# A change to a kernel

A Trainium2 kernel in Tile. Each change is traced through the code before it is run; then its result is given, and at the end why.

## The inputs

From the reference program:

~~~python
kernel_name = 'mk_cond_seq_d1_seqx_r2_a9e13e'
_drawn_inputs = setup_inputs
def setup_inputs(seed: int=0):
    np.random.seed(seed)
    _w = jnp.asarray
    def _rec_inputs():
        import jax
        import jax.numpy as jnp
        _rk = jax.random.key(seed)
        x = 7.22e-05 + 1 * jax.random.normal(jax.random.fold_in(_rk, 1), (2, 2048, 512), jnp.float32)
        _lenS = 2048 - jax.random.randint(jax.random.fold_in(_rk, 7), (2,), 0, max(1, 2048 // 4) + 1, jnp.int32)
        _lenS2 = 2048 - jax.random.randint(jax.random.fold_in(_rk, 8), (2,), 0, max(1, 2048 // 4) + 1, jnp.int32)
        cond_1024 = 0.0061147 + 1.02565 * jax.random.normal(jax.random.fold_in(_rk, 11), (2, 512), jnp.float32)
        return (x, cond_1024)
    x, cond_1024 = _rec_inputs()
    def _L0_cond_setup():
        import jax, jax.numpy as jnp
        import numpy as np
        DIM = 512
        FF_MULT = 2
        EPS = 1e-06
        def _ln(x):
            mu = jnp.mean(x, axis=-1, keepdims=True)
            var = jnp.mean(jnp.square(x - mu), axis=-1, keepdims=True)
            return (x - mu) * jax.lax.rsqrt(var + EPS)
        key = jax.random.key(seed)
        ks = jax.random.split(key, 12)
        b, n, d = (4, 1024, DIM)
        h = FF_MULT * d
        s = lambda fan_in: 1.0 / np.sqrt(fan_in)
        return {'x': jax.random.normal(ks[0], (b, n, d), jnp.float32), 't': jax.random.normal(ks[1], (b, d), jnp.float32), 'ada_w': jax.random.normal(ks[2], (d, 6 * d), jnp.float32) * s(d), 'ada_b': jnp.zeros((6 * d,), jnp.float32), 'ssm_w1': jax.random.normal(ks[3], (d, d), jnp.float32) * s(d), 'ssm_b1': jnp.zeros((d,), jnp.float32), 'ssm_w2': jax.random.normal(ks[4], (d, d), jnp.float32) * s(d), 'ssm_b2': jnp.zeros((d,), jnp.float32), 'ff_w1': jax.random.normal(ks[5], (d, h), jnp.float32) * s(d), 'ff_b1': jnp.zeros((h,), jnp.float32), 'ff_w2': jax.random.normal(ks[6], (h, d), jnp.float32) * s(h), 'ff_b2': jnp.zeros((d,), jnp.float32)}
    _L0_cond_all = _L0_cond_setup()
    _L0_cond_in = {k: v for k, v in _L0_cond_all.items() if k in ('ada_w', 'ada_b', 'ssm_w1', 'ssm_b1', 'ssm_w2', 'ssm_b2', 'ff_w1', 'ff_b1', 'ff_w2', 'ff_b2')}
    del _L0_cond_all
    return {'x': x, 'cond_1024': cond_1024, 'L0_cond_ada_w': _L0_cond_in['ada_w'], 'L0_cond_ada_b': _L0_cond_in['ada_b'], 'L0_cond_ssm_w1': _L0_cond_in['ssm_w1'], 'L0_cond_ssm_b1': _L0_cond_in['ssm_b1'], 'L0_cond_ssm_w2': _L0_cond_in['ssm_w2'], 'L0_cond_ssm_b2': _L0_cond_in['ssm_b2'], 'L0_cond_ff_w1': _L0_cond_in['ff_w1'], 'L0_cond_ff_b1': _L0_cond_in['ff_b1'], 'L0_cond_ff_w2': _L0_cond_in['ff_w2'], 'L0_cond_ff_b2': _L0_cond_in['ff_b2']}
def setup_inputs(seed=0):
    import zlib
    import numpy as np
    out = dict(_drawn_inputs(seed))
    spreads = {'L0_cond_ada_b': (0.0, 0.1),
     'L0_cond_ssm_b1': (0.0, 0.1),
     'L0_cond_ssm_b2': (0.0, 0.1),
     'L0_cond_ff_b1': (0.0, 0.1),
     'L0_cond_ff_b2': (0.0, 0.1)}
    factors = {}
    for name, (base, spread) in spreads.items():
        noise = np.random.default_rng([zlib.crc32(name.encode()), seed]).standard_normal(out[name].shape)
        drawn = base * np.exp(spread * noise) if base else spread * noise
        out[name] = jnp.asarray(drawn.astype(out[name].dtype))
    for name, factor in factors.items():
        out[name] = (out[name] * factor).astype(out[name].dtype)
    return out
~~~

## The kernel

This version passes the check below.

~~~python
from contextlib import ExitStack
import concourse.bass as bass
import concourse.tile as tile
from concourse import mybir
from concourse._compat import with_exitstack
from concourse.masks import make_identity
F32 = mybir.dt.float32
AF = mybir.ActivationFunctionType
ALU = mybir.AluOpType
EPS = 1e-06
@with_exitstack
def kernel_body(
    ctx: ExitStack,
    tc: tile.TileContext,
    x: bass.AP,
    cond: bass.AP,
    ada_w: bass.AP,
    ada_b: bass.AP,
    w1: bass.AP,
    b1: bass.AP,
    w2: bass.AP,
    b2: bass.AP,
    fw1: bass.AP,
    fb1: bass.AP,
    fw2: bass.AP,
    fb2: bass.AP,
    out: bass.AP,
):
    nc = tc.nc
    P = 128
    B, N, D = x.shape
    H = fw1.shape[1]
    KD = D // P
    KH = H // P
    C = 4
    TB = C * P
    HT = TB // 2
    NBLK = B * N // TB
    PER_B = N // TB
    NADA = ada_w.shape[1] // D
    const = ctx.enter_context(tc.tile_pool(name="const", bufs=1))
    big = ctx.enter_context(tc.tile_pool(name="big", bufs=8))
    sums = ctx.enter_context(tc.tile_pool(name="sums", bufs=5))
    work = ctx.enter_context(tc.tile_pool(name="work", bufs=1))
    small = ctx.enter_context(tc.tile_pool(name="small", bufs=3))
    ps_t = ctx.enter_context(tc.tile_pool(name="ps_t", bufs=2, space=bass.MemoryType.PSUM))
    ps_g = ctx.enter_context(tc.tile_pool(name="ps_g", bufs=2, space=bass.MemoryType.PSUM))
    ctx.enter_context(tc.manual_schedule())
    x_blk = x.flatten_outer_dims().rearrange("(i p c) d -> i p c d", p=P, c=C)
    out_blk = out.flatten_outer_dims().rearrange("(i p c) d -> i p c d", p=P, c=C)
    G = 32
    IDLE = 5
    R_COND, R_ADA = 0, B * KD
    R_B1 = R_ADA + NADA * KD
    R_FB1 = R_B1 + KD
    ROWS = R_FB1 + KH
    def big_tile(name):
        return big.tile([P, KD, D], F32, tag="big", name=name)
    xs = {}
    def load_x(i, pieces=1):
        xs[i] = big_tile(f"x_{i}")
        for s in range(pieces):
            c = slice(s * C // pieces, (s + 1) * C // pieces)
            nc.sync.dma_start(out=xs[i][:, c, :], in_=x_blk[i][:, c, :])
    ada = {}
    def load_ada(g):
        ada[g] = big_tile(f"ada_{g}")
        nc.sync.dma_start(
            out=ada[g], in_=ada_w[:, g * D : (g + 1) * D].rearrange("(k p) n -> p k n", p=P)
        )
    def load_w(name, w, t=None):
        if t is None:
            t = const.tile([P, w.shape[0] // P, w.shape[1]], F32, tag=name, name=name)
        nc.sync.dma_start(out=t, in_=w.rearrange("(k p) n -> p k n", p=P))
        return t
    def load_row(t, row):
        nc.sync.dma_start(out=t, in_=row.unsqueeze(0).to_broadcast([P, D]))
        return t
    rows = const.tile([ROWS, P], F32, tag="rows", name="rows")
    nc.scalar.dma_start(out=rows[R_COND:R_ADA, :], in_=cond.rearrange("b (k p) -> (b k) p", p=P))
    nc.scalar.dma_start(out=rows[R_ADA:R_B1, :], in_=ada_b.rearrange("(k p) -> k p", p=P))
    nc.scalar.dma_start(out=rows[R_B1:R_FB1, :], in_=b1.rearrange("(k p) -> k p", p=P))
    nc.scalar.dma_start(out=rows[R_FB1:ROWS, :], in_=fb1.rearrange("(k p) -> k p", p=P))
    ident = const.tile([P, P], F32, tag="ident", name="ident")
    make_identity(nc, ident)
    load_x(0, 2)
    load_ada(0)
    load_ada(1)
    w1_sb = load_w("w1", w1)
    load_ada(2)
    brows = big_tile("brows")
    nc.gpsimd.memset(brows[:, :2, :], 0.0)
    for n, g in enumerate((2, 5)):
        nc.scalar.dma_start(
            out=brows[:B, n, :], in_=ada_b[g * D : (g + 1) * D].unsqueeze(0).to_broadcast([B, D])
        )
    w2_sb = load_w("w2", w2)
    load_x(1)
    b2_bc = work.tile([P, D], F32, tag="gb", name="gb2_0", bufs=2)
    load_row(b2_bc, b2)
    load_ada(3)
    load_ada(4)
    fw1_sb = load_w("fw1", fw1)
    def ada_rows(g, bias):
        pa = ps_g.tile([P, D], F32, tag="x", name=f"pada_{g}")
        for k in range(KD):
            nc.tensor.matmul(
                pa[k * G : (k + 1) * G, :],
                silu[:, k, :],
                ada[g][:, k, :],
                start=True,
                stop=True,
                tile_position=(0, k * G),
            )
        t = work.tile([P, D], F32, tag="tmp", name=f"adarows_{g}", bufs=4)
        nc.vector.tensor_tensor(t, pa, bias, ALU.add)
        return t
    mods = {}
    def modulation(g0, part):
        g = g0 + part
        pa = ps_g.tile([P, D], F32, tag="x", name=f"pada_{g}")
        w = ada[g].rearrange("p k (n m q) -> p k m n q", n=KD, q=G)
        for k in range(KD):
            for m in range(P // G):
                nc.tensor.matmul(
                    pa[m * G : (m + 1) * G, :P],
                    silu[:, k, :],
                    w[:, k, m],
                    start=(k == 0),
                    stop=(k == KD - 1),
                    tile_position=(0, m * G),
                    skip_group_check=True,
                )
        turned = work.tile([P, KD, G], F32, tag="turned", name=f"turned_{g}", bufs=2)
        nc.vector.transpose(turned.rearrange("p n q -> p (n q)"), pa[:, :P])
        m = const.tile([P, KD, B], F32, tag=f"mod_{g0}_{part}", name=f"mod_{g0}_{part}")
        bias = colsT[:, R_ADA + g * KD : R_ADA + (g + 1) * KD]
        nc.vector.tensor_tensor(m, turned[:, :, :B], bias.unsqueeze(2).to_broadcast([P, KD, B]), ALU.add)
        mods[g0, part] = m
    gate = {}
    def gates(g, b, sums_g):
        pg = ps_t.tile([P, D], F32, tag="t", name=f"pgate_{g}_{b}")
        nc.tensor.matmul(pg, pick_bc[:, b, :], sums_g, start=True, stop=True)
        gate[g, b] = pg
        if b:
            gate[g, b] = work.tile([P, D], F32, tag="gate", name=f"gate_{g}_{b}", bufs=2)
            nc.scalar.activation(gate[g, b], pg, AF.Identity)
    def quarters(lo, hi, a, b):
        return {"11": lo[:, :, a], "12": hi[:, :, a], "21": lo[:, :, b], "22": hi[:, :, b]}
    def sums_of_first(q, s, eng):
        return [
            lambda: eng.tensor_tensor(s[1], q["11"], q["21"], ALU.subtract),
            lambda: eng.tensor_tensor(q["21"], q["21"], q["22"], ALU.add),
            lambda: eng.tensor_tensor(s[0], q["21"], q["11"], ALU.subtract),
            lambda: eng.tensor_tensor(s[2], q["12"], s[0], ALU.subtract),
        ]
    def sums_of_second(q, s, eng, last=None):
        last = last or eng
        return [
            lambda: eng.tensor_tensor(s[1], q["22"], q["12"], ALU.subtract),
            lambda: eng.tensor_tensor(q["12"], q["12"], q["11"], ALU.subtract),
            lambda: eng.tensor_tensor(s[0], q["22"], q["12"], ALU.subtract),
            lambda: last.tensor_tensor(s[2], q["21"], s[0], ALU.subtract),
        ]
    def first_operands(q, s):
        return {"P1": q["11"], "P2": q["12"], "P3": s[2], "P4": q["22"], "P5": q["21"], "P6": s[0], "P7": s[1]}
    def second_operands(q, s):
        return {"P1": q["11"], "P2": q["21"], "P3": q["22"], "P4": s[2], "P5": q["12"], "P6": s[0], "P7": s[1]}
    def thirds(t):
        return [t[:, j] for j in range(3)]
    def weight_of_first(name, w_sb):
        K, M = w_sb.shape[1], w_sb.shape[2]
        s = thirds(const.tile([P, 3, K // 2, M // 2], F32, tag=f"{name}_s", name=f"{name}_s"))
        lo, hi = w_sb[:, : K // 2, :], w_sb[:, K // 2 :, :]
        q = quarters(lo, hi, slice(0, M // 2), slice(M // 2, M))
        return first_operands(q, s), sums_of_first(q, s, nc.gpsimd)
    w2_s, fw2_s = [
        const.tile([P, 3, w.shape[0] // P // 2, D // 2], F32, tag=f"{n}_s", name=f"{n}_s")
        for n, w in (("w2", w2), ("fw2", fw2))
    ]
    def weight_of_second(w_sb, s, gt, engs):
        K = w_sb.shape[1]
        def fold(k):
            engs[k % len(engs)].tensor_tensor(w_sb[:, k, :], w_sb[:, k, :], gt, ALU.mult)
        ops = [lambda k=k: fold(k) for k in range(K)]
        lo, hi = w_sb[:, : K // 2, :], w_sb[:, K // 2 :, :]
        q = {
            "11": lo[:, :, : D // 2],
            "12": lo[:, :, D // 2 :],
            "21": hi[:, :, : D // 2],
            "22": hi[:, :, D // 2 :],
        }
        s = thirds(s)
        return second_operands(q, s), ops + sums_of_second(q, s, nc.gpsimd)
    Q = P // C
    ORDER = ("P1", "P2", "P6", "P5", "P7", "P3", "P4")
    BANK = {"P1": "y", "P6": "y", "P7": "y", "P4": "y", "P2": "x", "P5": "v", "P3": "v"}
    def group(name, kdim, lhs, rhs, after, hooks, parted=(), order=ORDER):
        ps = {}
        for p in order:
            b = BANK[p]
            fresh = b not in ps
            apart = p in parted
            if fresh:
                ps[b] = [
                    ps_g.tile([P, 2, HT], F32, tag=b, name=f"p{b}_{name}_{n}") for n in range(1 + apart)
                ]
            for j in range(2):
                for k in range(kdim):
                    nc.tensor.matmul(
                        ps[b][j * apart][:, j, :],
                        lhs(p, j, k),
                        rhs(p, j, k),
                        start=(fresh and j * (not apart) == 0 and k == 0),
                        stop=(p in ("P2", "P3", "P4") and k == kdim - 1),
                        skip_group_check=True,
                    )
                if apart:
                    after(p, {b: ps[b][j]}, slice(j, j + 1))
            if not apart:
                after(p, {b: ps[b][0]}, slice(0, 2))
            for op in hooks.get(p, ()):
                op()
    def hook(hooks, places, ops):
        for n, op in enumerate(ops):
            hooks.setdefault(places[min(n, len(places) - 1)], []).append(op)
    def tmp(name):
        return work.tile([P, 2, HT], F32, tag="tmp", name=name, bufs=4)
    class Norm:
        def __init__(self, i, which):
            self.i, self.which, self.name = i, which, f"{which}_{i}"
            self.xn = {}
        def stats(self):
            n = self.name
            self.mv = small.tile([P, C, nc.vector.BN_AGGR_DIM], F32, tag="mv", name=f"mv{n}")
            def op(c):
                st = small.tile([P, nc.vector.BN_STATS_DIM], F32, tag="st", name=f"st{n}_{c}")
                nc.vector.bn_stats(st, xs[self.i][:, c, :])
                nc.vector.bn_aggr(self.mv[:, c, :], st)
            return [lambda c=c: op(c) for c in range(C)]
        def scales(self, on_dve=False):
            n, v = self.name, nc.gpsimd
            ve = small.tile([P, C], F32, tag="ve", name=f"ve{n}")
            v.tensor_scalar(ve, self.mv[:, :, 1], EPS, None, ALU.add)
            r = small.tile([P, C], F32, tag="r", name=f"r{n}")
            v.tensor_tensor(r, ve, minus_half, ALU.pow)
            e = small.tile([P, C], F32, tag="e", name=f"e{n}")
            self.rstd = small.tile([P, C], F32, tag="rstd", name=f"rstd{n}")
            self.nmr = small.tile([P, C], F32, tag="nmr", name=f"nmr{n}")
            if on_dve:
                v = nc.vector
                v.tensor_tensor(e, r, ve, ALU.mult)
                v.scalar_tensor_tensor(e, e, -0.5, r, ALU.mult, ALU.mult)
                v.scalar_tensor_tensor(self.rstd, e, 1.5, r, ALU.add, ALU.mult)
                v.scalar_tensor_tensor(self.nmr, self.mv[:, :, 0], -1.0, self.rstd, ALU.mult, ALU.mult)
                return
            v.tensor_tensor(e, r, r, ALU.mult)
            v.tensor_tensor(e, e, ve, ALU.mult)
            v.tensor_scalar(e, e, -0.5, 1.5, ALU.mult, ALU.add)
            v.tensor_tensor(self.rstd, r, e, ALU.mult)
            v.tensor_tensor(self.nmr, self.mv[:, :, 0], self.rstd, ALU.mult)
            v.tensor_scalar(self.nmr, self.nmr, -1.0, None, ALU.mult)
        def blocks(self):
            return work.tile([P, C, KD, C, Q], F32, tag="blocks", name=f"blocks{self.name}")
        def normal(self, c, eng=None, on_pe=False):
            if c == 0:
                self.nT = big_tile(f"nT{self.name}")
                self.xn = self.blocks().rearrange("p m k c q -> p m (k c q)") if on_pe else self.nT
            t = self.xn[:, c, :]
            x_c = xs[self.i][:, c, :]
            if eng is None:
                nc.scalar.activation(
                    t, x_c, AF.Identity, bias=self.nmr[:, c : c + 1], scale=self.rstd[:, c : c + 1]
                )
            else:
                eng.tensor_scalar(
                    t, x_c, self.rstd[:, c : c + 1], self.nmr[:, c : c + 1], ALU.mult, ALU.add
                )
        def turn(self, c):
            if c == 0:
                self.bl = self.blocks()
            nc.vector.transpose(
                self.bl[:, :, :, c, :].rearrange("p m k q -> p k m q"),
                self.nT[:, c, :].rearrange("p (k m q) -> p k m q", k=KD, m=C),
            )
        def move(self):
            for a in range(C):
                for m in range(C):
                    nc.sync.dma_start(
                        out=self.nT[m * Q : (m + 1) * Q, a, :],
                        in_=self.bl[a * Q : (a + 1) * Q, m].rearrange("p k c q -> p (k c q)"),
                    )
        def transpose(self, k, pt=None):
            if pt is None:
                pt = ps_t.tile([P, TB], F32, tag="t", name=f"pt{self.name}_{k}")
            for c in range(C):
                nc.tensor.transpose(
                    pt[:, c * P : (c + 1) * P], self.xn[:, c, k * P : (k + 1) * P], ident
                )
            return pt
        def modulate(self, k, pt=None, eng=None):
            b = self.i // PER_B
            g0 = 0 if self.which == 1 else 3
            shift, scale = [mods[g0, part][:, k, b : b + 1] for part in range(2)]
            dst = self.nT.rearrange("p a (k c q) -> p a k c q", k=KD, c=C)[:, :, k]
            src = dst if pt is None else pt.rearrange("p (c a q) -> p a c q", c=C, a=C)
            if pt is None:
                dst = src = self.nT[:, :, k * P : (k + 1) * P]
            if eng is None:
                nc.scalar.activation(dst, src, AF.Identity, bias=shift, scale=scale)
            else:
                eng.tensor_scalar(dst, src, scale, shift, ALU.mult, ALU.add)
        def turned(self, on_dve=()):
            return [
                lambda k=k: self.modulate(k, self.transpose(k), nc.vector if k in on_dve else None)
                for k in range(KD)
            ]
        def moved(self):
            return [lambda k=k: self.modulate(k) for k in range(KD)]
        def summed(self, eng, last=None):
            s = thirds(sums.tile([P, 3, C, KD // 2, HT // C], F32, tag="s", name=f"nS{self.name}"))
            h = self.nT.rearrange("p a (k h r) -> p a k h r", k=KD, h=2)
            lo, hi = h[:, :, : KD // 2], h[:, :, KD // 2 :]
            q = {
                "11": lo[:, :, :, 0],
                "12": lo[:, :, :, 1],
                "21": hi[:, :, :, 0],
                "22": hi[:, :, :, 1],
            }
            self.ops = second_operands(q, s)
            return sums_of_second(q, s, eng, last)
    def hidden(name, rhs, wops, bT, func, lo, hi, g, hooks, order=ORDER):
        m0 = 2 * g
        half = bT.shape[1] // 2
        tmps = {}
        def bias(r):
            cols = bT[:, r * half + m0 : r * half + m0 + 2]
            return cols.unsqueeze(2).to_broadcast([P, 2, HT])
        def act(dst, src, col):
            nc.scalar.activation(dst[:, m0 : m0 + 2, col * HT : (col + 1) * HT], src, func)
        def after(p, ps, _):
            if p == "P1":
                tmps["s1"] = tmp(f"s1{name}")
                nc.vector.tensor_tensor(tmps["s1"], ps["y"], bias(0), ALU.add)
            elif p == "P2":
                nc.vector.tensor_tensor(tmps["s1"], ps["x"], tmps["s1"], ALU.add)
                act(lo, tmps["s1"], 0)
            elif p == "P6":
                tmps["u2"] = tmp(f"u2{name}")
                nc.vector.tensor_tensor(tmps["u2"], ps["y"], bias(0), ALU.add)
            elif p == "P5":
                tmps["s5"] = tmp(f"s5{name}")
                nc.vector.tensor_tensor(tmps["s5"], ps["v"], bias(1), ALU.add)
            elif p == "P7":
                nc.vector.tensor_tensor(tmps["s5"], ps["y"], tmps["s5"], ALU.add)
                act(hi, tmps["s5"], 1)
            elif p == "P3":
                nc.vector.tensor_tensor(tmps["u2"], ps["v"], tmps["u2"], ALU.add)
                act(lo, tmps["u2"], 1)
            else:
                for j in range(2):
                    nc.scalar.activation(
                        hi[:, m0 + j, :HT], ps["y"][:, j, :], func, bias=bT[:, half + m0 + j : half + m0 + j + 1]
                    )
        group(
            name,
            KD // 2,
            lambda p, j, k: wops[p][:, k, (m0 + j) * P : (m0 + j + 1) * P],
            lambda p, j, k: rhs[p][:, :, k, :].rearrange("p a (c q) -> p c a q", q=Q),
            after,
            hooks,
            order=order,
        )
    def residual(name, i, hops, wops, kdim, hooks, last=False, order=ORDER):
        xt = xs[i]
        F = D // 2
        q = {
            "11": xt[:, 0:2, :F],
            "12": xt[:, 0:2, F:],
            "21": xt[:, 2:4, :F],
            "22": xt[:, 2:4, F:],
        }
        dest = {"P1": "11", "P2": "11", "P6": "12", "P5": "22", "P7": "22", "P3": "12", "P4": "21"}
        def after(p, ps, js):
            d = q[dest[p]][:, js]
            nc.vector.tensor_tensor(d, ps[BANK[p]][:, js], d, ALU.add)
            if last and p in ("P7", "P4"):
                s = slice(2 + js.start, 2 + js.stop)
                f = slice(F, D) if p == "P7" else slice(0, F)
                nc.sync.dma_start(out=out_blk[i][:, s, f], in_=xt[:, s, f])
        parted = ("P1", "P6", "P7", "P4") if last else ()
        group(name, kdim, hops, lambda p, j, k: wops[p][:, k, :], after, hooks, parted, order)
    def biases(i, gb):
        return [
            lambda c=c: nc.gpsimd.tensor_tensor(xs[i][:, c, :], xs[i][:, c, :], gb, ALU.add)
            for c in range(C)
        ]
    def gate_bias(gt, row, name):
        t = work.tile([P, D], F32, tag="gb", name=name, bufs=2)
        load_row(t, row)
        nc.gpsimd.tensor_tensor(t, gt, t, ALU.mult)
        return t
    def store(i, half):
        s = slice(half * C // 2, (half + 1) * C // 2)
        nc.sync.dma_start(out=out_blk[i][:, s, :], in_=xs[i][:, s, :])
    class First:
        def __init__(self, i, rhs, hooks, order=ORDER):
            hA = big_tile(f"hA_{i}")
            self.i, self.lo, self.hi = i, hA[:, : KD // 2, :], hA[:, KD // 2 :, :]
            hidden(f"hA_{i}", rhs, w1_ops, b1T, AF.Gelu, self.lo, self.hi, 0, hooks, order)
        def summed(self, eng):
            s = thirds(sums.tile([P, 3, KD // 2, HT], F32, tag="s", name=f"hSA_{self.i}"))
            q = quarters(self.lo, self.hi, slice(0, HT), slice(HT, TB))
            self.ops = first_operands(q, s)
            return sums_of_first(q, s, eng)
        def __call__(self, p, j, k):
            return self.ops[p][:, k, j * P : (j + 1) * P]
    class Second:
        def __init__(self, i):
            self.i, self.lo, self.hi = i, big_tile(f"hClo_{i}"), big_tile(f"hChi_{i}")
            self.parts = {}
        def group(self, g, rhs, hooks):
            hidden(f"hC_{self.i}_{g}", rhs, fw1_ops, fb1T, AF.Gelu_apprx_tanh, self.lo, self.hi, g, hooks)
        def summed(self, g, eng):
            s = thirds(sums.tile([P, 3, 2, HT], F32, tag="s", name=f"hSC_{self.i}_{g}"))
            r = slice(2 * g, 2 * g + 2)
            q = quarters(self.lo[:, r, :], self.hi[:, r, :], slice(0, HT), slice(HT, TB))
            self.parts[g] = first_operands(q, s)
            return sums_of_first(q, s, eng)
        def __call__(self, p, j, k):
            return self.parts[k // 2][p][:, k % 2, j * P : (j + 1) * P]
    def run(ops):
        for op in ops:
            op()
    EARLY, ALL = ("P1", "P2", "P6", "P5", "P7"), ORDER
    FIRST = ("P1", "P2", "P5", "P6", "P7", "P3", "P4")
    n1 = {0: Norm(0, 1), 1: Norm(1, 1)}
    minus_half = const.tile([P, C], F32, tag="minus_half", name="minus_half")
    nc.gpsimd.memset(minus_half, -0.5)
    silu = const.tile([P, KD, G], F32, tag="silu", name="silu")
    nc.gpsimd.memset(silu, 0.0)
    unread = small.tile([P, C], F32, tag="unread", name="unread", bufs=1)
    nc.scalar.activation(unread, minus_half, AF.Silu)
    colsT = const.tile([P, ROWS], F32, tag="colsT", name="colsT")
    pt = ps_t.tile([P, 512], F32, tag="t", name="rowsT")
    b1T = colsT[:, R_B1:R_FB1]
    fb1T = colsT[:, R_FB1:ROWS]
    idle = ps_g.tile([P, C, P], F32, tag="v", name="idle")
    for n in range(IDLE):
        if n == IDLE - 1:
            nc.tensor.transpose(pt[:, :ROWS], rows, ident[:ROWS, :ROWS])
        nc.tensor.matmul(
            idle, ident, ident.unsqueeze(1).to_broadcast([P, C, P]), start=True, stop=True
        )
    run(n1[0].stats())
    nc.vector.tensor_copy(colsT, pt[:, :ROWS])
    nc.scalar.activation(
        silu[:, :, :B].rearrange("p k b -> p b k"),
        colsT[:, R_COND:R_ADA].rearrange("p (b k) -> p b k", b=B),
        AF.Silu,
    )
    for g in (1, 4):
        rows_g = colsT[:, R_ADA + g * KD : R_ADA + (g + 1) * KD]
        nc.vector.tensor_scalar(rows_g, rows_g, 1.0, None, ALU.add)
    pick = const.tile([P, B], F32, tag="pick", name="pick")
    nc.vector.tensor_reduce(
        pick,
        ident.rearrange("p (k q) -> p q k", q=G)[:, :B, :],
        axis=mybir.AxisListType.X,
        op=ALU.add,
    )
    pick_bc = const.tile([P, B, P], F32, tag="pick_bc", name="pick_bc")
    nc.vector.tensor_copy(pick_bc, pick.unsqueeze(2).to_broadcast([P, B, P]))
    n1[0].scales(on_dve=True)
    w1_ops, w1_sums = weight_of_first("w1", w1_sb)
    run(w1_sums)
    modulation(0, 0)
    for c in range(C):
        n1[0].normal(c, nc.vector if c % 2 else None, on_pe=True)
    modulation(0, 1)
    pts = {}
    def transposed(k):
        pts[k] = n1[0].transpose(k, ps_g.tile([P, TB], F32, tag="yv"[k % 2], name=f"pt1_0_{k}"))
    for k in range(KD):
        transposed(k)
    for k in range(KD):
        n1[0].modulate(k, pts[k], nc.vector if k % 2 else None)
    n1_sums = n1[0].summed(nc.vector)
    run(n1_sums[:2])
    load_ada(5)
    fw2_sb = load_w("fw2", fw2)
    gb, hA = {2: b2_bc}, {}
    found = {}
    def ssm_gate():
        gates(2, 0, found["rows"])
        found["w2"] = weight_of_second(w2_sb, w2_s, gate[2, 0], (nc.vector,))
        nc.vector.tensor_tensor(b2_bc, gate[2, 0], b2_bc, ALU.mult)
    def fold2(lo, hi):
        return [lambda k=k: found["w2"][1][k]() for k in range(lo, hi)]
    hooks = {}
    hook(hooks, ("P1",), n1_sums[2:3])
    hook(hooks, ("P2",), [lambda: found.update(rows=ada_rows(2, brows[:, 0, :]))] + n1_sums[3:])
    st = n1[1].stats()
    hook(hooks, ("P5",), [ssm_gate] + biases(0, b2_bc) + fold2(0, 2))
    hook(hooks, ("P6",), [lambda: gates(2, 1, found["rows"])] + fold2(2, 7))
    hook(hooks, ("P7",), st[:2])
    hook(hooks, ("P3",), st[2:])
    hA[0] = First(0, n1[0].ops, hooks, FIRST)
    w2_ops = found["w2"][0]
    hA_sums = hA[0].summed(nc.vector)
    hooks = {}
    hook(hooks, ("P1",), [n1[1].scales] + fold2(7, 8) + hA_sums[:2])
    hook(hooks, ("P2",), hA_sums[2:] + [lambda: modulation(3, 0)])
    hook(hooks, ("P2",), [lambda c=c: n1[1].normal(c, on_pe=True) for c in range(C)])
    hook(hooks, ("P6",), [lambda: modulation(3, 1)])
    hook(hooks, ("P7", "P3", "P4"), n1[1].turned())
    n2 = {0: Norm(0, 2)}
    st = n2[0].stats()
    hook(hooks, ("P3",), st[:2])
    residual("oA_0", 0, hA[0], w2_ops, KD // 2, hooks, order=FIRST)
    fw1_ops, fw1_sums = weight_of_first("fw1", fw1_sb)
    run(fw1_sums)
    run(n1[1].summed(nc.vector))
    hooks = {}
    hook(hooks, ("P1",), st[2:] + [n2[0].scales])
    hook(hooks, ("P2",), [lambda c=c: n2[0].normal(c, on_pe=True) for c in range(C)])
    hook(hooks, ("P2",), biases(1, gb[2]))
    hook(hooks, ("P6",), [lambda: found.update(rows=ada_rows(5, brows[:, 1, :]))])
    hook(hooks, ("P3", "P3", "P4", "P4"), n2[0].turned((1, 3)))
    hA[1] = First(1, n1[1].ops, hooks, FIRST)
    def ff_gate():
        for b in reversed(range(B)):
            gates(5, b, found["rows"])
        found["fw2"] = weight_of_second(fw2_sb, fw2_s, gate[5, 0], (nc.vector,))
    n2_sums = n2[0].summed(nc.vector, nc.gpsimd)
    run(n2_sums[:2])
    fb2_bc = work.tile([P, D], F32, tag="gb", name="gb5_0", bufs=2)
    load_row(fb2_bc, fb2)
    load_x(2)
    gb[5] = fb2_bc
    def fold5(lo, hi):
        return [lambda k=k: found["fw2"][1][k]() for k in range(lo, hi)]
    def gb5_0():
        nc.vector.tensor_tensor(fb2_bc, gate[5, 0], fb2_bc, ALU.mult)
    first_hooks = {}
    hook(first_hooks, ("P1",), [ff_gate])
    hook(first_hooks, ("P1", "P2"), n2_sums[2:])
    hook(first_hooks, ("P6", "P5", "P7", "P3"), fold5(0, 4))
    fold = None
    for i in range(NBLK):
        nxt, nx2, last = i + 1 < NBLK, i + 2 < NBLK, i + 1 == NBLK
        if nx2:
            n1[i + 2] = Norm(i + 2, 1)
        hooks = {} if i else first_hooks
        if nxt:
            hook(hooks, EARLY if i else ("P2",), hA[i + 1].summed(nc.gpsimd))
        if nx2:
            hook(hooks, ("P2", "P3", "P4"), n1[i + 2].stats())
        if fold:
            hook(hooks, ("P5", "P7"), fold[:2])
        hC = Second(i)
        hC.group(0, n2[i].ops, hooks)
        def second_group(hooks):
            if nx2:
                hook(hooks, ("P1",), [n1[i + 2].scales])
                hook(hooks, EARLY, [lambda c=c: n1[i + 2].normal(c) for c in range(C)])
                hook(hooks, ("P7", "P3", "P3", "P4"), [lambda c=c: n1[i + 2].turn(c) for c in range(C)])
                hook(hooks, ("P4",), [n1[i + 2].move])
            if i == 0:
                hook(hooks, ("P1", "P2", "P6", "P5"), fold5(4, 8))
                hook(hooks, ("P7",), fold5(8, 12) + [gb5_0] + biases(0, gb[5]))
            if fold:
                hook(hooks, EARLY, fold[2:6])
            hC.group(1, n2[i].ops, hooks)
        def ssm_residual(hooks):
            if nx2:
                hook(hooks, ("P7",), n1[i + 2].moved())
            if fold:
                hook(hooks, EARLY, fold[6:8])
                hook(hooks, ("P7",), fold[8:])
            n2[i + 1] = Norm(i + 1, 2)
            hook(hooks, ("P3", "P4"), n2[i + 1].stats())
            residual(f"oA_{i + 1}", i + 1, hA[i + 1], w2_ops, KD // 2, hooks)
        def norm_2(hooks, turns, then):
            hook(hooks, ("P1",), [n2[i + 1].scales] + [lambda c=c: n2[i + 1].normal(c) for c in range(C)])
            hook(hooks, turns, [lambda c=c: n2[i + 1].turn(c) for c in range(C)])
            hook(hooks, (then,), [n2[i + 1].move])
        early = nxt and not nx2
        hooks = {}
        hook(hooks, EARLY, hC.summed(0, nc.gpsimd))
        if early:
            ssm_residual(hooks)
            hooks = {}
            norm_2(hooks, ("P6", "P6", "P5", "P7"), "P7")
        second_group(hooks)
        if i == 0:
            fw2_ops = found["fw2"][0]
        hooks = {}
        hook(hooks, ("P1", "P1", "P1", "P2") if early else EARLY, hC.summed(1, nc.gpsimd))
        if nx2:
            ssm_residual(hooks)
            hooks = {}
        elif not nxt:
            for p in EARLY:
                run(hooks.get(p, ()))
            hooks = {}
        fold = None
        if nx2:
            norm_2(hooks, ("P2", "P2", "P6"), "P6")
        if i + 3 < NBLK:
            hook(hooks, ("P6",), [lambda: load_x(i + 3)])
        refold2 = (i + 2) % PER_B == 0 and nx2
        if refold2:
            hook(hooks, ("P1",), [lambda: load_w("w2", w2, w2_sb)])
        if nx2:
            if refold2:
                gb[2] = gate_bias(gate[2, (i + 2) // PER_B], b2, "gb2_1")
            hook(hooks, ("P1", "P2"), n1[i + 2].summed(nc.gpsimd))
            hook(hooks, ("P2", "P6"), biases(i + 2, gb[2]))
        if nxt:
            hook(hooks, ("P5" if early else "P3",), n2[i + 1].moved())
        hook(hooks, ("P3",), [lambda: store(i, 0)])
        residual(f"oC_{i}", i, hC, fw2_ops, KH // 2, hooks, last)
        if not last:
            store(i, 1)
        if nxt:
            run(n2[i + 1].summed(nc.vector if early else nc.gpsimd))
        refold5 = (i + 1) % PER_B == 0 and nxt
        if refold5:
            load_w("fw2", fw2, fw2_sb)
            gb[5] = gate_bias(gate[5, (i + 1) // PER_B], fb2, "gb5_1")
            fw2_ops, fold = weight_of_second(
                fw2_sb, fw2_s, gate[5, (i + 1) // PER_B], (nc.vector,)
            )
        hooks = {}
        if nxt:
            hook(hooks, EARLY, biases(i + 1, gb[5]))
        if refold2:
            w2_ops, w2_fold = weight_of_second(w2_sb, w2_s, gate[2, (i + 2) // PER_B], (nc.gpsimd,))
            hook(hooks, ALL, w2_fold)
        if nx2:
            hA[i + 2] = First(i + 2, n1[i + 2].ops, hooks)
        else:
            for p in ORDER:
                run(hooks.get(p, ()))
_INS = [
    "x",
    "cond_1024",
    "L0_cond_ada_w",
    "L0_cond_ada_b",
    "L0_cond_ssm_w1",
    "L0_cond_ssm_b1",
    "L0_cond_ssm_w2",
    "L0_cond_ssm_b2",
    "L0_cond_ff_w1",
    "L0_cond_ff_b1",
    "L0_cond_ff_w2",
    "L0_cond_ff_b2",
]
_OUTS = [((2, 2048, 512), "float32")]
def kernel(**inputs):
    import numpy as _np
    import concourse.bacc as _bacc
    import concourse.tile as _tile
    from concourse import mybir as _mybir
    from concourse.bass_utils import run_bass_kernel_spmd as _run
    nc = _bacc.Bacc("TRN2", target_bir_lowering=False, num_devices=1)
    arrays, args = {}, []
    for name in _INS:
        a = _np.ascontiguousarray(inputs[name])
        arrays[f"in_{name}_dram"] = a
        args.append(
            nc.dram_tensor(
                f"in_{name}_dram", a.shape, _mybir.dt.from_np(a.dtype), kind="ExternalInput"
            ).ap()
        )
    for i, (shape, dtype) in enumerate(_OUTS):
        dt = _mybir.dt.from_np(_np.dtype(dtype))
        args.append(nc.dram_tensor(f"out_{i}_dram", shape, dt, kind="ExternalOutput").ap())
    with _tile.TileContext(nc) as tc:
        kernel_body(tc, *args)
    r = _run(nc, [arrays], core_ids=[0])
    got = tuple(r.results[0][f"out_{i}_dram"] for i in range(len(_OUTS)))
    return got[0]
~~~

## The check

Each version is built for the chip and then run in the instruction-level simulator with its race detector on. The run must end, and the outputs must be finite and agree with the reference within bounds. A version can fail by a data race, a semaphore race, a deadlock, NaN or inf, wrong values, a read of memory that it has not written, or a refusal by the build. The simulator fills memory that was never written with NaN and refuses most reads of bytes that still belong to an earlier tile. Tile gives a tile its slot at its first write; tiles of one tag take their slots in the order in which the code first writes them, while other ready work may be reordered; a deadlock over slots is found when the kernel is built. The race detector takes semaphore waits and drains, with what follows from them, as order. Queue order serves between TensorE's matmuls and transposes, except in the row-tile case below; on another engine it does not order a compute instruction's write after an earlier compute instruction's read, whatever the distance. It also counts as data races, when nothing orders them, two engines on one PSUM bank and 32-partition quadrant, reads included; two matmuls from different row tiles of one tiling mode into one bank and quadrant; and two Pool instructions in which different Q7 cores both read or both write the same 16 partitions, the cores being counted from each operand's start partition. A wait on an engine's compute instruction covers its earlier compute instructions. Most reads of SBUF or PSUM bytes last written under another tensor's name are refused, padding included.

## Change 1, to the kernel above

~~~diff
--- before.py
+++ after.py
@@ -95,26 +95,12 @@
             out=brows[:B, n, :], in_=ada_b[g * D : (g + 1) * D].unsqueeze(0).to_broadcast([B, D])
         )
     w2_sb = load_w("w2", w2)
-    load_x(1)
     b2_bc = work.tile([P, D], F32, tag="gb", name="gb2_0", bufs=2)
     load_row(b2_bc, b2)
+    load_x(1)
     load_ada(3)
     load_ada(4)
     fw1_sb = load_w("fw1", fw1)
-    def ada_rows(g, bias):
-        pa = ps_g.tile([P, D], F32, tag="x", name=f"pada_{g}")
-        for k in range(KD):
-            nc.tensor.matmul(
-                pa[k * G : (k + 1) * G, :],
-                silu[:, k, :],
-                ada[g][:, k, :],
-                start=True,
-                stop=True,
-                tile_position=(0, k * G),
-            )
-        t = work.tile([P, D], F32, tag="tmp", name=f"adarows_{g}", bufs=4)
-        nc.vector.tensor_tensor(t, pa, bias, ALU.add)
-        return t
     mods = {}
     def modulation(g0, part):
         g = g0 + part
@@ -137,14 +123,25 @@
         bias = colsT[:, R_ADA + g * KD : R_ADA + (g + 1) * KD]
         nc.vector.tensor_tensor(m, turned[:, :, :B], bias.unsqueeze(2).to_broadcast([P, KD, B]), ALU.add)
         mods[g0, part] = m
-    gate = {}
-    def gates(g, b, sums_g):
+    gate, gate_rows = {}, {}
+    def rows_of_gates(g):
+        pa = ps_g.tile([P, D], F32, tag="x", name=f"pada_{g}")
+        for k in range(KD):
+            nc.tensor.matmul(
+                pa[k * G : (k + 1) * G, :],
+                silu[:, k, :],
+                ada[g][:, k, :],
+                start=True,
+                stop=True,
+                tile_position=(0, k * G),
+            )
+        r = work.tile([P, D], F32, tag="grows", name=f"grows_{g}", bufs=2)
+        nc.vector.tensor_tensor(r, pa, brows[:, (2, 5).index(g), :], ALU.add)
+        gate_rows[g] = r
+    def make_gate(g, b):
         pg = ps_t.tile([P, D], F32, tag="t", name=f"pgate_{g}_{b}")
-        nc.tensor.matmul(pg, pick_bc[:, b, :], sums_g, start=True, stop=True)
+        nc.tensor.matmul(pg, pick_bc[:, b, :], gate_rows[g], start=True, stop=True)
         gate[g, b] = pg
-        if b:
-            gate[g, b] = work.tile([P, D], F32, tag="gate", name=f"gate_{g}_{b}", bufs=2)
-            nc.scalar.activation(gate[g, b], pg, AF.Identity)
     def quarters(lo, hi, a, b):
         return {"11": lo[:, :, a], "12": hi[:, :, a], "21": lo[:, :, b], "22": hi[:, :, b]}
     def sums_of_first(q, s, eng):
@@ -395,11 +392,9 @@
             lambda c=c: nc.gpsimd.tensor_tensor(xs[i][:, c, :], xs[i][:, c, :], gb, ALU.add)
             for c in range(C)
         ]
-    def gate_bias(gt, row, name):
-        t = work.tile([P, D], F32, tag="gb", name=name, bufs=2)
-        load_row(t, row)
-        nc.gpsimd.tensor_tensor(t, gt, t, ALU.mult)
-        return t
+    def gate_bias(g, b, row, name):
+        t = load_row(work.tile([P, D], F32, tag="gb", name=name, bufs=2), row)
+        return t, lambda: nc.vector.tensor_tensor(t, gate[g, b], t, ALU.mult)
     def store(i, half):
         s = slice(half * C // 2, (half + 1) * C // 2)
         nc.sync.dma_start(out=out_blk[i][:, s, :], in_=xs[i][:, s, :])
@@ -492,17 +487,18 @@
     gb, hA = {2: b2_bc}, {}
     found = {}
     def ssm_gate():
-        gates(2, 0, found["rows"])
+        make_gate(2, 0)
         found["w2"] = weight_of_second(w2_sb, w2_s, gate[2, 0], (nc.vector,))
+    def gb2_0():
         nc.vector.tensor_tensor(b2_bc, gate[2, 0], b2_bc, ALU.mult)
     def fold2(lo, hi):
         return [lambda k=k: found["w2"][1][k]() for k in range(lo, hi)]
     hooks = {}
     hook(hooks, ("P1",), n1_sums[2:3])
-    hook(hooks, ("P2",), [lambda: found.update(rows=ada_rows(2, brows[:, 0, :]))] + n1_sums[3:])
+    hook(hooks, ("P2",), [lambda: rows_of_gates(2)] + n1_sums[3:])
     st = n1[1].stats()
-    hook(hooks, ("P5",), [ssm_gate] + biases(0, b2_bc) + fold2(0, 2))
-    hook(hooks, ("P6",), [lambda: gates(2, 1, found["rows"])] + fold2(2, 7))
+    hook(hooks, ("P5",), [ssm_gate] + fold2(0, 2))
+    hook(hooks, ("P6",), [gb2_0] + biases(0, b2_bc) + fold2(2, 7))
     hook(hooks, ("P7",), st[:2])
     hook(hooks, ("P3",), st[2:])
     hA[0] = First(0, n1[0].ops, hooks, FIRST)
@@ -525,12 +521,11 @@
     hook(hooks, ("P1",), st[2:] + [n2[0].scales])
     hook(hooks, ("P2",), [lambda c=c: n2[0].normal(c, on_pe=True) for c in range(C)])
     hook(hooks, ("P2",), biases(1, gb[2]))
-    hook(hooks, ("P6",), [lambda: found.update(rows=ada_rows(5, brows[:, 1, :]))])
+    hook(hooks, ("P6",), [lambda: rows_of_gates(5)])
     hook(hooks, ("P3", "P3", "P4", "P4"), n2[0].turned((1, 3)))
     hA[1] = First(1, n1[1].ops, hooks, FIRST)
     def ff_gate():
-        for b in reversed(range(B)):
-            gates(5, b, found["rows"])
+        make_gate(5, 0)
         found["fw2"] = weight_of_second(fw2_sb, fw2_s, gate[5, 0], (nc.vector,))
     n2_sums = n2[0].summed(nc.vector, nc.gpsimd)
     run(n2_sums[:2])
@@ -579,13 +574,17 @@
                 hook(hooks, EARLY, fold[6:8])
                 hook(hooks, ("P7",), fold[8:])
             n2[i + 1] = Norm(i + 1, 2)
-            hook(hooks, ("P3", "P4"), n2[i + 1].stats())
+            st = n2[i + 1].stats()
+            hook(hooks, ("P3", "P4"), st[:2] if early else st)
+            late_stats.extend(st[2:] if early else ())
             residual(f"oA_{i + 1}", i + 1, hA[i + 1], w2_ops, KD // 2, hooks)
         def norm_2(hooks, turns, then):
-            hook(hooks, ("P1",), [n2[i + 1].scales] + [lambda c=c: n2[i + 1].normal(c) for c in range(C)])
+            hook(hooks, ("P1",), late_stats + [n2[i + 1].scales])
+            hook(hooks, ("P1",), [lambda c=c: n2[i + 1].normal(c) for c in range(C)])
             hook(hooks, turns, [lambda c=c: n2[i + 1].turn(c) for c in range(C)])
             hook(hooks, (then,), [n2[i + 1].move])
         early = nxt and not nx2
+        late_stats = []
         hooks = {}
         hook(hooks, EARLY, hC.summed(0, nc.gpsimd))
         if early:
@@ -614,29 +613,34 @@
             hook(hooks, ("P1",), [lambda: load_w("w2", w2, w2_sb)])
         if nx2:
             if refold2:
-                gb[2] = gate_bias(gate[2, (i + 2) // PER_B], b2, "gb2_1")
+                b = (i + 2) // PER_B
+                gb[2], multiply = gate_bias(2, b, b2, f"gb2_{b}")
+                hook(hooks, ("P1",), [lambda: make_gate(2, b), multiply])
             hook(hooks, ("P1", "P2"), n1[i + 2].summed(nc.gpsimd))
             hook(hooks, ("P2", "P6"), biases(i + 2, gb[2]))
         if nxt:
             hook(hooks, ("P5" if early else "P3",), n2[i + 1].moved())
+        if early:
+            hook(hooks, ("P7", "P7", "P3", "P3"), n2[i + 1].summed(nc.vector))
         hook(hooks, ("P3",), [lambda: store(i, 0)])
         residual(f"oC_{i}", i, hC, fw2_ops, KH // 2, hooks, last)
         if not last:
             store(i, 1)
-        if nxt:
-            run(n2[i + 1].summed(nc.vector if early else nc.gpsimd))
+        if nx2:
+            run(n2[i + 1].summed(nc.gpsimd))
         refold5 = (i + 1) % PER_B == 0 and nxt
         if refold5:
             load_w("fw2", fw2, fw2_sb)
-            gb[5] = gate_bias(gate[5, (i + 1) // PER_B], fb2, "gb5_1")
-            fw2_ops, fold = weight_of_second(
-                fw2_sb, fw2_s, gate[5, (i + 1) // PER_B], (nc.vector,)
-            )
+            b = (i + 1) // PER_B
+            make_gate(5, b)
+            gb[5], multiply = gate_bias(5, b, fb2, f"gb5_{b}")
+            multiply()
+            fw2_ops, fold = weight_of_second(fw2_sb, fw2_s, gate[5, b], (nc.vector,))
         hooks = {}
         if nxt:
             hook(hooks, EARLY, biases(i + 1, gb[5]))
         if refold2:
-            w2_ops, w2_fold = weight_of_second(w2_sb, w2_s, gate[2, (i + 2) // PER_B], (nc.gpsimd,))
+            w2_ops, w2_fold = weight_of_second(w2_sb, w2_s, gate[2, b], (nc.vector,))
             hook(hooks, ALL, w2_fold)
         if nx2:
             hA[i + 2] = First(i + 2, n1[i + 2].ops, hooks)
~~~

### Trace

1. The hunks, in order.
- `load_x(1)` moves behind `load_row(b2_bc, b2)`; sync queue, tags "big" and "gb".
- `ada_rows` becomes `rows_of_gates`; its result moves from tag "tmp" to a new tag "grows", [128,512] fp32, bufs=2.
- `gates` becomes `make_gate`; the SBUF copy under tag "gate" is removed, so every gate stays in PSUM, pool `ps_t`, tag "t", bufs=2.
- `gate_bias` returns the tile and a deferred multiply on VectorE.
- The `b2_bc` multiply becomes `gb2_0`; it and `biases(0)` move from P5 to P6; `gates(2, 1)` is dropped there.
- `ff_gate` makes only gate (5,0).
- `late_stats` defers two stats ops on the early trip.
- `make_gate(2, b)` is hooked into `oC_i` when `refold2`; `n2[i+1].summed` is hooked on the early trip.
- `make_gate(5, b)` is called when `refold5`; the w2 fold moves to VectorE and reads `gate[2, b]`.

2. Constants: B=2, N=2048, TB=512, NBLK=8, PER_B=4. `refold2` needs (i+2)%4==0 and i+2<8: i=2 only (i=6 fails `nx2`). `refold5` needs (i+1)%4==0 and i+1<8: i=3 only. `early` is i=6.

3. Does `b` hold the right value at each use? At i=2, `b = 4 // 4 = 1`. The lambda `make_gate(2, b)` runs inside `residual("oC_2")`, and `refold5` is false on that trip, so `gate[2, b]` in the later `weight_of_second` is still (2,1). It was set by the P1 hook before that line is evaluated. At i=3, `b = 4 // 4 = 1`. The `multiply` closure uses the `b` argument of `gate_bias` and looks up `gate[g, b]` when called; both calls follow `make_gate`. The names resolve to batch 1.

4. Operand legality. Gates (2,1) and (5,1) are now PSUM operands. The Trainium skill, PSUM — Partial Sum Buffer, states that GpSimd has no PSUM access and that a VectorE instruction may take one tensor input from PSUM. Readers: `multiply` is `nc.vector.tensor_tensor(t, gate[g, b], t, ...)`; `fold(k)` uses `engs`, which is `(nc.vector,)` in all four calls. Each has one PSUM input. The GpSimd ops in `sums_of_second(q, s, nc.gpsimd)` read only `w_sb` and `s`; `biases` reads `xs` and `gb`. All readers of a gate bank are on one engine, and follow the matmul by a tracked dependency.

5. Slots of tag "t", two of them, in write order. Start: `rowsT` (released after `tensor_copy(colsT, ...)`), then `pgate_2_0` at P5 of `hA_0`. Its readers: `fold2(0, 2)` at P5, `gb2_0` and folds 2, 3 at P6. `fold2(7, 8)` is a GpSimd sum. It is released in `hA_0`, before `n1[1].turned()` writes its four `pt` tiles in `oA_0`; the four of `n2[0].turned` follow in `hA_1`, each read by its own modulate. `pgate_5_0` is written at P1 of `hC_0_0` and read until `gb5_0` at P7 of the second group. In the loop, Norms use `turn`, `move` and `moved`, none of which takes a "t" tile. `pgate_2_1` is written at P1 of `oC_2`, with both slots free, and last read by fold 3 in `hA_4` (places ALL: P1, P2, P6, P5). `pgate_5_1` is written after `oC_3`; it is read by `multiply`, then at i=4 by `fold[:2]`, `fold[2:6]`, `fold[6:8]`, eight k for KH=8. At most one gate is live at a time, so no slot wait closes a cycle. PSUM tags are unchanged: t, x, y, v at two banks each, eight banks.

6. Tag "grows": two tiles, `grows_2` and `grows_5`, two slots; neither waits. Each is wholly written by `tensor_tensor(r, pa, brows[...])`: four matmuls of 32 columns cover partitions 0..127 of `pa`, and `brows[:, :2, :]` is memset before the row DMAs. Index `(2, 5).index(g)` gives 0 and 1, as `enumerate((2, 5))` loaded them. `brows` is last read at the same hook as before. Space: "gate" took 2×2048 bytes, "grows" takes 2×2048 bytes; the total stands, and "tmp" loses two long holders.

7. Tag "gb", two slots: `gb2_0`, `gb5_0`, `gb2_1`, `gb5_1`. `gb2_1` is loaded before `oC_2` and needs the slot of `gb2_0`, last read by `biases(3, gb[2])` in `oC_1`, earlier in code. `gb5_1` needs the slot of `gb5_0`, last read by `biases(3, gb[5])` in `hA_4`, at the end of i=2. Does `biases(4, gb[2])` see the gated value? `multiply` sits at P1, `biases` at P2 and P6; read after write on `gb2_1`.

8. The moved `biases(0, b2_bc)`. FIRST runs P1, P2, P5, P6. At P6 the list is `gb2_0`, then the four adds, so `b2_bc` is gated once before it is added. `xs[0]` was normalised earlier, and `oA_0` adds to it later. `biases(1)` in `hA_1` reads the same gated tile.

9. Weight refold. `load_w("w2", w2, w2_sb)` at P1 of `oC_2` follows `oA_3`, run in `ssm_residual` at i=2 with batch-0 weights. Folds run in `hA_4`, sums at P7, P3, P4, P4; `oA_4` at i=3 uses them. The four folds on VectorE precede the GpSimd sums through dependencies on `w2_sb`. For fw2, block 4 first uses `fw2_ops` in `oC_4`, after `fold[8:]` at P7 of `oA_5`.

10. `load_x(1)` order. "big" first writes remain x_0, ada_0, ada_1, ada_2, brows, x_1, ada_3, ada_4: eight slots, same sequence; only a "gb" load moved past.

11. `late_stats` at i=6. In `oA_7` stats c=0 sits at P3 and c=1 at P4; chunks 0:2 are complete after P3 (dest "11": P1, P2; "12": P6, P3). `norm_2` is called after `ssm_residual`, so `late_stats` holds c=2, 3, placed at P1 of `hC_6_1` ahead of `scales`. Chunks 2:4 are complete after P4 of `oA_7`. All four columns of `mv` are written before `scales`. No other `mv` tile is written between, since `nx2` is false. On other trips the list is empty; `early` is bound before the call.

12. `n2[7].summed` hooked into `oC_6`. `moved()` with place ("P5",) puts all four modulates at P5; ORDER then gives P7, P7, P3, P3 for the sums, so they read modulated `nT`. Does tag "s" (five slots) have room at P7? Live: `hSC_6_0`, `hSC_6_1` (read by `oC_6`). `nS2_6` ended with `hC_6_1`, `hSA_7` with `oA_7`, `nS1_7` with `hA_7` at i=5. `nS2_7` is the third; `hSC_7_0`, `hSC_7_1` follow later. The slot it takes was released by instructions earlier in code. `self.ops` is set when `summed` is called, before i=7 reads it. `run(...)` now needs `nx2`, so i=0..5 sum once there, i=6 once by hook, i=7 not at all.

13. Weighing. No fault was found in values, slots, space or operands. The riskiest new access is the long-held PSUM gate `pgate_5_1`, read across three groups of i=4; it is closed by `(nc.vector,)` in `weight_of_second(fw2_sb, fw2_s, gate[5, b], (nc.vector,))` and by no other "t" tile being written in that span. Next is the slot of `nS2_7`, closed by the count in step 12. The version should pass.

Verdict before the run: it passes the check (chance of passing: 88 in 100).

### Result

The version passed the check.

## Why change 1 passed

A near version failed with a data race:

~~~text
PsumBankConflict: PSUM bank conflict (core 0): PE WRITE(pgate_2_0_297) and the earlier PE WRITE(pgate_2_0_297) both use PSUM bank 1, partitions 0-31, and nothing orders them: the earlier instruction is PE instruction #83 and engine PE is only synchronized with PE instructions through #78. PSUM collision: two Tensor Engine matmuls from different row tiles (stationary operands at SBUF partitions 0 and 32, tiling mode 32x128) write the same PSUM bank quadrant (partitions 0-127 and 0-127) without ordering. The PE array runs different row tiles of one tiling mode concurrently; on trn2 this is NRT error 1004 (PSUM_COLLISION) at 4 or more fp32 columns per matmul and silently wrong sums at 1-2 colum [cut]
~~~

From that version to this one (the hunks that bear on the fault; 4 others are left out):

~~~diff
--- before.py
+++ after.py
@@ -134,21 +126,20 @@
     gate, gate_rows = {}, {}
     def rows_of_gates(g):
-        r = const.tile([P, P], F32, tag=f"grows_{g}", name=f"grows_{g}")
-        nc.vector.tensor_tensor(r, ada_rows(g), rows_bias[g], ALU.add)
+        pa = ps_g.tile([P, D], F32, tag="x", name=f"pada_{g}")
+        for k in range(KD):
+            nc.tensor.matmul(
+                pa[k * G : (k + 1) * G, :],
+                silu[:, k, :],
+                ada[g][:, k, :],
+                start=True,
+                stop=True,
+                tile_position=(0, k * G),
+            )
+        r = work.tile([P, D], F32, tag="grows", name=f"grows_{g}", bufs=2)
+        nc.vector.tensor_tensor(r, pa, brows[:, (2, 5).index(g), :], ALU.add)
         gate_rows[g] = r
     def make_gate(g, b):
         pg = ps_t.tile([P, D], F32, tag="t", name=f"pgate_{g}_{b}")
-        parts = pg.rearrange("p (n m q) -> p m n q", n=KD, q=G)
-        for m in range(P // G):
-            s = slice(m * G, (m + 1) * G)
-            nc.tensor.matmul(
-                parts[:, m],
-                pick[s, b, :],
-                gate_rows[g][s, :],
-                start=True,
-                stop=True,
-                tile_position=(m * G, 0),
-                skip_group_check=True,
-            )
+        nc.tensor.matmul(pg, pick_bc[:, b, :], gate_rows[g], start=True, stop=True)
         gate[g, b] = pg
     def quarters(lo, hi, a, b):
~~~

The change keeps every gate in a PSUM bank of tag "t", so the writer and the readers of that bank are the exposed place. Readers: `fold(k)` gets `(nc.vector,)` in all four calls of `weight_of_second`; `multiply`, `gb2_0` and `gb5_0` are VectorE ops with one PSUM input each. Writer: `nc.tensor.matmul(pg, pick_bc[:, b, :], gate_rows[g], start=True, stop=True)` fills 128 partitions × 512 fp32 columns in one instruction, so no second row tile meets it. The passing kernel has the same single matmul in `gates`.

The near version wrote `pg` with four matmuls at `tile_position=(m * G, 0)`, stationary operands `pick[s, b, :]` at partitions 0, 32, 64, 96, all into one bank. The message names two PE writes of `pgate_2_0_297` from row tiles at partitions 0 and 32, that is m=0 and m=1. The rule is stated in the message and in the Trainium skill, PSUM — Partial Sum Buffer: different row tiles may not use one bank at once, and software must order them. Each matmul wrote 4×32 = 128 columns, above the 4-column mark for error 1004; the two sources agree.

The four matmuls in `rows_of_gates` use `tile_position=(0, k * G)`: one row tile, four column tiles, one quadrant each, which that page allows. On the chip: not run.

The trace in hindsight. Steps 4 and 5 decided it: every gate reader is on VectorE with one PSUM input, and tag "t" holds at most one live gate. No step examined the TensorE writes into `pgate` or `pada` for row tiles, the hazard the near run shows; step 6 counted only the partitions covered, and both writes were carried over from the passing kernel. Step 4's "tracked dependency" and step 9's ordering rest on Tile's tracking, not on a printed line. The pass settles, for this check, the two risks ranked in step 13: `pgate_5_1` read across three groups, and the slot of `nS2_7`.

To carry over. When a matmul result stays in PSUM for later use, check that each reader's engine may read PSUM with a single PSUM input, and compare the `tile_position` of all matmuls writing that bank. Different column tiles on separate quadrants may share it; different row tiles of one tiling mode need separate banks or quadrants, or explicit order.
